# A change to a kernel

A Trainium2 kernel in raw Bass. Each change is traced through the code before it is run; then its result is given, and at the end why.

## The inputs

The reference program's inputs, by name, type and shape:

~~~text
x: float32 [4, 384, 64, 64]
L0_conv_ln_w: float32 [384]
L0_conv_ln_b: float32 [384]
L0_conv_in_proj_w: float32 [1536, 384]
L0_conv_conv_w: float32 [768, 1, 4]
L0_conv_conv_b: float32 [768]
L0_conv_x_proj_w: float32 [56, 768]
L0_conv_dt_w: float32 [768, 24]
L0_conv_dt_b: float32 [768]
L0_conv_A_log: float32 [768, 16]
L0_conv_D: float32 [768]
L0_conv_out_proj_w: float32 [384, 768]
L1_conv_qkv_w: float32 [1152, 384]
L1_conv_proj_w: float32 [384, 384]
L1_conv_proj_b: float32 [384]
~~~

## The kernel

This version passes the check below. Parts that the changes do not touch are left out, as marked.

~~~python
from contextlib import ExitStack
import numpy as np
import concourse.bass as bass
from concourse import mybir
F32 = mybir.dt.float32
ALU = mybir.AluOpType
ACT = mybir.ActivationFunctionType
AX = mybir.AxisListType
P = 128
NBATCH, DIM, L = 4, 384, 4096
NJ = DIM // P
CH = 512
CPB = L // CH
NCH = NBATCH * CPB
DIN = 2 * DIM
ND = DIN // P
NS = 16
RANK = DIM // 16
NT = CH // P
HALO = 3
GROUP_PARTS = 4
HEADS, HD, WIN = 8, DIM // 8, 64
HP = 64
NU = HEADS // 2
BY_POOL = (2, 5, 8, 11)
BY_DVE = tuple(n for n in range(NS) if n not in BY_POOL)
# ... lines 27 to 32 stand in the diff
def build(nc, x, ln_w, ln_b, w_in, conv_w, conv_b, w_x, w_dt, dt_b, a_log, d_skip, w_out,
          w_q, w_k, w_v, w_p, proj_b, out):
    xc_d = nc.dram_tensor("xc_spill", (NCH + 1, P, ND, CH), F32).ap()
    z_d = nc.dram_tensor("z_spill", (NCH + 1, P, ND, CH), F32).ap()
    bc_d = nc.dram_tensor("bc_spill", (NCH + 1, 2 * NS, CH), F32).ap()
    x1_d = nc.dram_tensor("x1", (NCH + 1, P, NJ, CH), F32).ap()
    with ExitStack() as ctx:
        ident = ctx.enter_context(nc.sbuf_tensor("ident", [P, P], F32))
        quarter = ctx.enter_context(nc.sbuf_tensor("quarter", [P, P], F32))
        mean_w = ctx.enter_context(nc.sbuf_tensor("mean_w", [P, P], F32))
        eps_col = ctx.enter_context(nc.sbuf_tensor("eps_col", [P, 1], F32))
        stats = ctx.enter_context(nc.sbuf_tensor("stats", [P, (NCH + 1) * NJ * 6], F32))
        gsc = ctx.enter_context(nc.sbuf_tensor("gsc", [P, NCH], F32))
        gbi = ctx.enter_context(nc.sbuf_tensor("gbi", [P, NCH], F32))
        input_statistics(nc, x, ident, quarter, mean_w, eps_col, stats)
        group_affine(nc, "in", stats, quarter, eps_col, gsc, gbi)
        scan_layer(nc, x, ln_w, ln_b, w_in, conv_w, conv_b, w_x, w_dt, dt_b, a_log, d_skip, w_out,
                   xc_d, z_d, bc_d, x1_d, ident, mean_w, eps_col, stats, gsc, gbi)
        group_affine(nc, "mid", stats, quarter, eps_col, gsc, gbi)
        attention_layer(nc, x1_d, w_q, w_k, w_v, w_p, proj_b, out, ident, gsc, gbi)
def input_statistics(nc, x, ident, quarter, mean_w, eps_col, stats):
    RX = 4
    with ExitStack() as ctx:
# ... lines 56 to 61 left out
        def _(sp):
            with sp.Fori(0, NCH // RX) as g:
# ... lines 64 to 67 left out
        def _(dve):
            dve.sem_inc(done, RX * NJ)
            nc.vector.memset(stats[:, 0:NJ * 6], 0.0)
            nc.vector.memset(eps_col[:], 1e-5)
            nc.vector.memset(mean_w[:], 1.0 / DIM)
            with dve.Fori(0, NCH // RX) as g:
                for r in range(RX):
                    dve.wait_ge(loaded[r], g * 16 + 16)
                    for j in range(NJ):
                        at = (g * RX + (r + 1)) * (NJ * 6) + j * 6
                        nc.vector.bn_stats(stats[:, bass.ds(at, 6)], xt[:, r, j, :]).then_inc(done, 1)
# ... lines 79 to 94 left out
def group_affine(nc, tag, stats, quarter, eps_col, gsc, gbi):
    with ExitStack() as ctx:
# ... lines 97 to 109 left out
        def _(dve):
            per = CPB * NJ * 6
            for b in range(NBATCH):
                s = stats[:, NJ * 6 + b * per:NJ * 6 + (b + 1) * per]
# ... lines 114 to 117 left out
            nc.vector.tensor_tensor(dev[:], mv[:, :, 0], pm[:, 0:NBATCH], ALU.subtract).then_inc(dv, 1)
            dve.wait_ge(dv, 6)
            nc.vector.tensor_tensor(sq[:], dev[:], dev[:], ALU.mult).then_inc(dv, 1)
            dve.wait_ge(dv, 7)
            nc.vector.tensor_tensor(sq[:], sq[:], mv[:, :, 1], ALU.add).then_inc(dv, 1)
            dve.wait_ge(ac, 2)
            nc.vector.scalar_tensor_tensor(out=bi[:], in0=pm[:, 0:NBATCH], scalar=-1.0, in1=rs[:],
                                           op0=ALU.mult, op1=ALU.mult).then_inc(dv, 1)
# ... lines 126 to 137 left out
        def _(act):
# ... lines 139 to 142 left out
            nc.scalar.activation(rs[:], rs[:], ACT.Exp, scale=-0.5).then_inc(ac, 1)
            act.wait_ge(ac, 2)
def scan_layer(nc, x, ln_w, ln_b, w_in, conv_w, conv_b, w_x, w_dt, dt_b, a_log, d_skip, w_out,
               xc_d, z_d, bc_d, x1_d, ident, mean_w, eps_col, stats, gsc, gbi):
    with ExitStack() as ctx:
        def sb(name, shape):
            return ctx.enter_context(nc.sbuf_tensor(name, shape, F32))
        def sem(name):
            return ctx.enter_context(nc.semaphore(name))
# ... lines 152 to 155 left out
        cw = sb("cw", [P, ND, HALO + 1])
        cb = sb("cb", [P, ND])
        dtb = sb("dtb", [P, ND])
        dsk = sb("dsk", [P, ND])
        neg_a = sb("neg_a", [P, ND, NS])
        lnw = sb("lnw", [P, NJ])
        lnb = sb("lnb", [P, NJ])
        in_b = sb("in_b", [P, 2 * ND])
        xs = sb("xs", [P, NJ, CH])
        xn = sb("xn", [P, NJ, CH])
        xb = sb("xb", [P, 2, HALO + CH])
        halo = sb("halo", [P, ND, HALO])
# ... lines 168 to 173 stand in the diff
        sp_w = sb("sp_w", [P, CH])
        sp_r = sb("sp_r", [P, CH])
        dt = sb("dt", [P, 2, CH])
        u = sb("u", [P, 2, CH])
        xj = sb("xj", [P, 2, CH])
        zj = sb("zj", [P, 2, CH])
        dx = sb("dx", [P, CH])
        bb = sb("bb", [P, NS, CH])
        cc = sb("cc", [P, NS, CH])
        dbx = sb("dbx", [P, RH, CH])
        h = sb("h", [P, RH, CH])
        hc = sb("hc", [P, RC, CH])
        state = sb("state", [P, ND, NS])
        yt_s = sb("yt_s", [P, CH])
        yg = sb("yg", [P, ND, CH])
        def bank(name):
            return ctx.enter_context(nc.psum_tensor(name, [P, 512], F32))
# ... lines 191 to 194 left out
        p_g = [bank("p_g0"), bank("p_g1")]
# ... lines 196 to 201 left out
        s_hcv = sem("hc_dve")
        s_hcg = sem("hc_pool")
        s_hcf = sem("hc_used")
# ... lines 205 to 216 left out
        s_res = sem("residual_done")
        s_stat = sem("stats_done")
        s_lna = sem("ln_act")
        s_lnm = sem("ln_mm")
        s_lnd = sem("ln_dve")
        s_im = sem("in_mm")
        s_iev = sem("in_copied")
        s_cv = sem("conv_done")
        s_si = sem("silu_done")
        s_xm = sem("x_mm")
        s_xd = sem("xd_done")
        s_rl = sem("residual_loaded")
        s_xl = sem("x_loaded")
        s_os = sem("x1_stored")
        s_xcs = [sem(f"xc_stored{k}") for k in range(3)]
        s_zs = [sem(f"z_stored{k}") for k in range(3)]
        s_bcs = sem("bc_stored")
        s_bl = [sem(f"b_loaded{q}") for q in range(4)]
        s_cl = [sem(f"c_loaded{q}") for q in range(4)]
        s_xjl = [sem("xj_loaded0"), sem("xj_loaded1")]
# ... lines 237 to 242 stand in the diff
                with eng.Fori(0, CPB - 1) as c:
                    body(b * CPB + c, "chunk", b)
                body(b * CPB + (CPB - 1), "last", b)
        @block.sync
        def _(sp):
            for dst, src in ((win, w_in), (wx, w_x), (wdt, w_dt), (wout, w_out), (cw, conv_w), (cb, conv_b),
                             (dtb, dt_b), (dsk, d_skip), (neg_a, a_log), (lnw, ln_w), (lnb, ln_b)):
                sp.dma_start(dst[:], src).then_inc(s_w, 16)
# ... lines 251 to 257 stand in the diff
                sp.dma_start(xc_d[q, :, 2 * k:2 * k + 2, :], xc[:, 2 * k:2 * k + 2, :]).then_inc(s_xcs[k], 16)
                sp.dma_start(z_d[q, :, 2 * k:2 * k + 2, :], zt[:]).then_inc(s_zs[k], 16)
            def store_bc(q):
                sp.wait_ge(s_xd, q + 1)
                sp.dma_start(bc_d[q], xd[32:64, :]).then_inc(s_bcs, 16)
            def load_b(q, k):
                src = bc_d[q, 4 * k:4 * k + 4, :].rearrange("(o n) t -> o n t", o=1).to_broadcast([P, 4, CH])
                sp.dma_start(bb[:, 4 * k:4 * k + 4, :], src).then_inc(s_bl[k], 16)
            def load_c(q, k):
                src = bc_d[q, NS + 4 * k:NS + 4 * k + 4, :].rearrange("(o n) t -> o n t", o=1).to_broadcast([P, 4, CH])
                sp.dma_start(cc[:, 4 * k:4 * k + 4, :], src).then_inc(s_cl[k], 16)
            def load_tile(i, d):
                m, r = i * ND + d, d % 2
                if not isinstance(m, int):
                    sp.compute_val(i * 16 + 16)
                    sp.compute_val(m + C_ONE)
                sp.wait_ge(s_gate, m + C_ONE)
                if d % 2 == 0:
                    sp.wait_ge(s_xcs[d // 2], i * 16 + 16)
# ... lines 277 to 283 stand in the diff
            sp.wait_ge(s_bcs, 16)
            for k in range(4):
                load_b(0, k)
                load_c(0, k)
            load_tile(0, 0)
            def body(i, kind, b):
                if kind == "image":
# ... lines 291 to 304 stand in the diff
                        store_bc(q)
                        load_tile(q, 0)
                        sp.wait_ge(s_bcs, q * 16 + 16)
                        for k in range(4):
                            e = i * (ND * NS) + 5 * NS + 4 * k + 4
                            sp.wait_ge(s_dbx, e + C_DBX)
                            load_b(q, k)
                            v = i * (ND * NDV) + 5 * NDV + sum(n < 4 * k + 4 for n in BY_DVE) + C_HCV
                            g = i * (ND * NPL) + 5 * NPL + sum(n < 4 * k + 4 for n in BY_POOL)
                            sp.compute_val(v)
                            sp.compute_val(g)
                            sp.wait_ge(s_hcv, v)
# ... lines 317 to 326 stand in the diff
            sp.wait_ge(s_xjl[0], (NCH * 3 + 1) * 16)
            sp.wait_ge(s_zjl[0], (NCH * 3 + 1) * 16 + C_ONE)
        @block.scalar
        def _(act):
            act.sem_inc(s_exp, C_EXP)
            act.sem_inc(s_jit, C_JIT)
            act.sem_inc(s_yts, C_ONE)
            act.preload_act_table_set(EXP_LN)
            act.wait_ge(s_w, 16 * 11)
            nc.scalar.activation(neg_a[:], neg_a[:], ACT.Exp).then_inc(s_prepa, 1)
            act.wait_ge(s_prepm, 1)
            nc.scalar.activation(in_b[:], p_dt[:, 0:2 * ND], ACT.Copy).then_inc(s_prepa, 1)
            act.wait_ge(s_prepa, 2)
            act.wait_ge(s_prep, 8)
            def scale(q, j):
                if j == 0:
                    act.wait_ge(s_xl, q * 16 + 16)
                    act.wait_ge(s_prep, 8)
                at = bass.ds(q % NCH, 1)
                nc.scalar.activation(xs[:, j, :], xs[:, j, :], ACT.Identity, scale=gsc[:, at],
# ... lines 347 to 373 stand in the diff
                    act.wait_ge(s_cv, q * 36 + 6 * t + 5)
                    nc.scalar.activation(xc[:, t, :], xc[:, t, :], ACT.Silu, bias=cb[:, t:t + 1]).then_inc(s_si, 1)
                act.wait_ge(s_iev, q * 12 + 4 * k + 4)
                nc.scalar.activation(zt[:], zt[:], ACT.Silu).then_inc(s_si, 1)
                act.preload_act_table_set(EXP_LN)
            def copy_xd(q):
                act.wait_ge(s_xm, q + 1)
                act.wait_ge(s_bcs, q * 16)
                act.wait_ge(s_dtm, q * ND)
                nc.scalar.activation(xd[:], p_g[1][0:64, :], ACT.Copy).then_inc(s_xd, 1)
            def softplus(i, d, step):
# ... lines 385 to 389 left out
                elif step == 1:
                    act.wait_ge(s_jit, m * 6 + 1 + C_JIT)
                    nc.scalar.activation(sp_e[:], sp_e[:], ACT.Exp, scale=-1.0).then_inc(s_jit, 1)
                elif step == 2:
                    nc.scalar.activation(sp_r[:], p_dt[:], ACT.Relu, bias=dtb[:, d:d + 1]).then_inc(s_jit, 1)
                elif step == 3:
                    act.wait_ge(s_xjl[r], (i * 3 + d // 2 + 1) * 16)
                    act.wait_ge(s_dxu, m)
                    nc.scalar.activation(dx[:], xj[:, r, :], ACT.Copy, scale=dsk[:, d:d + 1]).then_inc(s_jit, 1)
                elif step == 4:
                    act.wait_ge(s_dt, m * 4 + 1)
                    nc.scalar.activation(sp_l[:], sp_w[:], ACT.Ln).then_inc(s_jit, 1)
                else:
                    act.wait_ge(s_re, m + 1)
                    nc.scalar.activation(sp_e[:], sp_e[:], ACT.Square, scale=0.5 ** 0.5).then_inc(s_jit, 1)
            def copy_y(i, d):
                m = i * ND + d
                act.wait_ge(s_hcf, m * NS + C_HCF)
                act.wait_ge(s_yb, m + C_ONE)
                nc.scalar.activation(yt_s[:], p_yt[(d + 1) % 2][:], ACT.Copy).then_inc(s_yts, 1)
            def prepare(q):
                for j in range(NJ):
                    scale(q, j)
                for j in range(NJ):
                    square(q, j)
                ln_rstd(q)
                exp_rstd(q)
                for k in range(12):
                    copy_in(q, k)
                    if k % 4 == 3:
                        silu(q, k // 4)
                copy_xd(q)
            prepare(0)
            for s in range(6):
                softplus(0, 0, s)
            def body(i, kind, b):
                if kind == "image":
                    return
                q = i + 1
                for d in range(ND):
                    m = i * ND + d
                    for n in range(NS):
                        if n == 0:
                            act.wait_ge(s_dt, m * 4 + 4)
# ... lines 434 to 461 stand in the diff
        def _(dve):
            dve.sem_inc(s_scan, C_SCAN)
            dve.sem_inc(s_hcv, C_HCV)
            dve.sem_inc(s_res, C_RES)
            dve.sem_inc(s_gate, C_ONE)
            dve.sem_inc(s_state, C_ONE)
            nc.vector.memset(p_yt[1][:], 0.0).then_inc(s_prep, 1)
            nc.vector.memset(zj[:, 1, :], 0.0).then_inc(s_prep, 1)
            nc.vector.memset(yg[:], 0.0).then_inc(s_prep, 1)
            nc.vector.memset(halo[:], 0.0).then_inc(s_prep, 1)
            dve.wait_ge(s_w, 16 * 11)
            dve.wait_ge(s_prepa, 1)
            nc.vector.tensor_scalar(neg_a[:], neg_a[:], -1.0, None, ALU.mult).then_inc(s_prep, 1)
            dve.wait_ge(s_prepm, 1)
            for j in range(NJ):
                nc.vector.tensor_scalar(win[:, j, :], win[:, j, :], lnw[:, j:j + 1], None, ALU.mult)\
                    .then_inc(s_prep, 1)
            dve.wait_ge(s_prep, 8)
# ... lines 480 to 491 stand in the diff
                if step == 0:
# ... lines 493 to 499 stand in the diff
                    if t % 2 == 0:
                        dve.wait_ge(s_xcs[t // 2], q * 16)
                    nc.vector.tensor_scalar(xc[:, t, :], xb[:, r, 0:CH], cw[:, t, 0:1], None, ALU.mult)\
                        .then_inc(s_cv, 1)
                elif step < 5:
                    dve.wait_ge(s_cv, base + step)
                    nc.vector.scalar_tensor_tensor(out=xc[:, t, :], in0=xb[:, r, step - 1:step - 1 + CH],
                                                   scalar=cw[:, t, step - 1:step], in1=xc[:, t, :],
                                                   op0=ALU.mult, op1=ALU.add).then_inc(s_cv, 1)
                else:
                    nc.vector.tensor_copy(halo[:, t, :], xb[:, r, CH:CH + HALO]).then_inc(s_cv, 1)
            def clear_halo(q, b):
                dve.wait_ge(s_cv, q * 36)
                nc.vector.memset(halo[:], 0.0).then_inc(s_prep, 1)
                dve.wait_ge(s_prep, b * 2 + 10)
            def softplus(i, d, step):
                m = i * ND + d
                if step == 0:
                    dve.wait_ge(s_jit, m * 6 + 2 + C_JIT)
                    nc.vector.tensor_scalar(sp_w[:], sp_e[:], 1.0, None, ALU.add).then_inc(s_dt, 1)
                elif step == 1:
                    dve.wait_ge(s_jit, m * 6 + 5 + C_JIT)
                    nc.vector.scalar_tensor_tensor(out=sp_w[:], in0=sp_w[:], scalar=1.0, in1=sp_l[:],
                                                   op0=ALU.subtract, op1=ALU.subtract).then_inc(s_dt, 1)
                elif step == 2:
# ... lines 525 to 528 left out
                else:
                    dve.wait_ge(s_dt, m * 4 + 3)
                    dve.wait_ge(s_exp, m * NS)
                    dve.wait_ge(s_u, m)
                    nc.vector.tensor_tensor(dt[:, d % 2, :], sp_r[:], sp_w[:], ALU.subtract).then_inc(s_dt, 1)
            def gate(i, d):
                m, e, r = i * ND + d, (d - 1) % ND, (d + 1) % 2
                dve.wait_ge(s_yb, m + 1 + C_ONE)
                if d > 0:
                    dve.wait_ge(s_zjl[r], (i * 3 + e // 2 + 1) * 16 + C_ONE)
                else:
                    dve.wait_ge(s_zjl[r], i * (3 * 16) + C_ONE)
                if d == 1:
                    dve.wait_ge(s_om, i * NJ + NJ)
                nc.vector.tensor_tensor(yg[:, e, :], zj[:, r, :], p_yb[:], ALU.mult).then_inc(s_gate, 1)
            def residual(i, j):
# ... lines 545 to 555 stand in the diff
                dve.wait_ge(s_dbx, e + 1 + C_DBX)
                if (n - RH) % NS in BY_DVE:
                    back = BY_DVE.index((n - RH) % NS) + 1 - (NDV if n < RH else 0)
                    dve.wait_ge(s_hcv, m * NDV + back + C_HCV)
                else:
                    dve.wait_ge(s_hcg, m * NPL + BY_POOL.index(n - RH) + 1)
                dve.wait_ge(s_state, m * 4 + n // 4 + C_ONE)
                nc.vector.tensor_tensor_scan(h[:, n % RH, :], p_da[n % 2][:], dbx[:, n % RH, :],
                                             state[:, d, n:n + 1], ALU.mult, ALU.add).then_inc(s_scan, 1)
            def times_c(i, d, n):
# ... lines 566 to 572 stand in the diff
                dve.wait_ge(s_scan, (i * ND + d) * NS + 4 * k + 4 + C_SCAN)
                nc.vector.tensor_copy(state[:, d, 4 * k:4 * k + 4], h[:, :, CH - 1]).then_inc(s_state, 1)
            def prepare(q):
                for j in range(NJ):
                    centre(q, j)
                for j in range(NJ):
                    normalise(q, j)
                for t in range(ND):
                    for s in range(6):
                        conv(q, t, s)
            prepare(0)
            for s in range(4):
                softplus(0, 0, s)
            def body(i, kind, b):
                if kind == "image":
                    dve.wait_ge(s_state, i * (ND * 4) + C_ONE)
                    dve.wait_ge(s_scan, i * (ND * NS) + C_SCAN)
                    nc.vector.memset(state[:], 0.0).then_inc(s_prep, 1)
                    return
                dve.wait_ge(s_prep, b * 2 + 9)
                q = i + 1
                for d in range(ND):
                    for n in range(NS):
                        scan(i, d, n)
                        if n and n - 1 in BY_DVE:
# ... lines 598 to 623 stand in the diff
            for j in range(NJ):
                residual(NCH, j)
                statistics(NCH, j)
        @block.gpsimd
        def _(pool):
            pool.sem_inc(s_dbx, C_DBX)
            pool.sem_inc(s_u, C_U)
            def relu_e(i, d):
                m = i * ND + d
                pool.wait_ge(s_jit, m * 6 + 3 + C_JIT)
                nc.gpsimd.tensor_tensor(sp_r[:], sp_r[:], sp_e[:], ALU.add).then_inc(s_re, 1)
            def dt_x(i, d):
# ... lines 636 to 638 left out
                pool.wait_ge(s_dbx, m * NS)
                nc.gpsimd.tensor_tensor(u[:, r, :], dt[:, r, :], xj[:, r, :], ALU.mult).then_inc(s_u, 1)
            def times_b(i, d, n):
# ... lines 642 to 646 left out
                pool.wait_ge(s_scan, m * NS + n + 1)
                nc.gpsimd.tensor_tensor(dbx[:, n % RH, :], u[:, d % 2, :], bb[:, n, :], ALU.mult)\
                    .then_inc(s_dbx, 1)
            def times_c(i, d, n):
                e = (i * ND + d) * NS + n
# ... lines 652 to 655 left out
                nc.gpsimd.tensor_tensor(hc[:, n % RC, :], h[:, n % RH, :], cc[:, n, :], ALU.mult)\
# ... lines 657 to 659 left out
            def body(i, kind, b):
                if kind == "image":
                    return
                for d in range(ND):
                    for n in range(NS):
# ... lines 665 to 677 left out
        @block.tensor
        def _(pe):
            pe.sem_inc(s_hcf, C_HCF)
            pe.sem_inc(s_yb, C_ONE)
            pe.wait_ge(s_w, 16 * 11)
            for t in range(2 * ND):
                for j in range(NJ):
                    last = nc.tensor.matmul(p_dt[:, t:t + 1], win[:, j, t * P:(t + 1) * P], lnb[:, j:j + 1],
                                            start=j == 0, stop=j == NJ - 1)
            last.then_inc(s_prepm, 1)
            pe.wait_ge(s_prepa, 2)
# ... lines 689 to 695 stand in the diff
            def variance(q):
# ... lines 697 to 706 stand in the diff
                    pe.wait_ge(s_lna, q * 8 + 7)
                else:
                    pe.wait_ge(s_iev, q * 12 + k - 1)
                for j in range(NJ):
                    last = nc.tensor.matmul(p_g[(k + 1) % 2][:], win[:, j, t * P:(t + 1) * P], xn[:, j, :],
                                            start=j == 0, stop=j == NJ - 1)
                last.then_inc(s_im, 1)
            def project_x(q):
                pe.wait_ge(s_si, q * 9 + 8)
                pe.wait_ge(s_iev, q * 12 + 11)
                for t in range(ND):
                    last = nc.tensor.matmul(p_g[1][0:64, :], wx[:, t, :], xc[:, t, :], start=t == 0, stop=t == ND - 1)
                last.then_inc(s_xm, 1)
            def project_dt(i, d):
                m = i * ND + d
                if d == 0:
                    pe.wait_ge(s_xd, i + 1)
# ... lines 724 to 733 stand in the diff
                    pe.wait_ge(s_res, i * NJ + 1 + C_RES)
                for t in range(ND):
                    last = nc.tensor.matmul(p_g[j % 2][:], wout[:, t, j, :], yg[:, t, :],
                                            start=t == 0, stop=t == ND - 1)
                last.then_inc(s_om, 1)
            def add_skip(i, d):
                m = i * ND + d
                pe.wait_ge(s_jit, m * 6 + 4 + C_JIT)
                pe.wait_ge(s_yts, m + C_ONE)
                for b in range(NT):
                    last = nc.tensor.matmul(p_yt[d % 2][:, b * P:(b + 1) * P], dx[:, b * P:(b + 1) * P], ident[:],
                                            start=b == 0, stop=False, is_transpose=True, skip_group_check=True)
                last.then_inc(s_dxu, 1)
            def add_state(i, d, n):
                m = i * ND + d
                if n in BY_DVE:
                    pe.wait_ge(s_hcv, m * NDV + BY_DVE.index(n) + 1 + C_HCV)
                else:
                    pe.wait_ge(s_hcg, m * NPL + BY_POOL.index(n) + 1)
                for b in range(NT):
                    last = nc.tensor.matmul(p_yt[d % 2][:, b * P:(b + 1) * P], hc[:, n % RC, b * P:(b + 1) * P],
                                            ident[:], start=False, stop=n == NS - 1, is_transpose=True,
                                            skip_group_check=True)
                last.then_inc(s_hcf, 1)
            def turn_back(i, d):
# ... lines 759 to 761 left out
                for b in range(NT):
                    last = nc.tensor.matmul(p_yb[:, b * P:(b + 1) * P], yt_s[:, b * P:(b + 1) * P], ident[:],
                                            start=True, stop=True, is_transpose=True)
                last.then_inc(s_yb, 1)
            def prepare(q):
                mean(q)
                variance(q)
                for k in range(12):
                    project_in(q, k)
                project_x(q)
            prepare(0)
            project_dt(0, 0)
            def body(i, kind, b):
                if kind == "image":
                    return
                q = i + 1
# ... lines 778 to 794 stand in the diff
                                project_dt(i, d + 1)
                            else:
                                project_dt(q, 0)
                        add_state(i, d, n)
# ... lines 799 to 805 stand in the diff
            return ctx.enter_context(nc.sbuf_tensor(name, shape, F32))
        def sem(name):
            return ctx.enter_context(nc.semaphore(name))
        def bank(name, shape=(P, 512)):
            return ctx.enter_context(nc.psum_tensor(name, list(shape), F32))
        wq = sb("wq", [P, NJ, NU, P])
        wk = sb("wk", [P, NJ, NU, P])
        wv = sb("wv", [P, NJ, DIM])
        wp = sb("wp", [P, NU, NJ, P])
        pb = sb("pb", [P, NJ])
        x1s = sb("x1s", [P, 2, NJ, CH])
        xn = sb("axn", [P, 2, NJ, CH])
# ... lines 818 to 833 left out
        s_xl = [sem("a_x0"), sem("a_x1")]
        s_os = [sem("a_out0"), sem("a_out1")]
# ... lines 836 to 851 left out
        def pairs(eng, body):
            with eng.Fori(0, NCH // 2) as half:
# ... lines 854 to 856 left out
        def _(sp):
            for dst, src in ((wq, w_q), (wk, w_k), (wv, w_v), (wp, w_p), (pb, proj_b)):
                sp.dma_start(dst[:], src).then_inc(s_w, 16)
            for s in s_os:
                sp.sem_inc(s, C_ATT)
            sp.dma_start(x1s[:, 0], x1[1]).then_inc(s_xl[0], 16)
            def body(g, half, r):
                if r == 0:
                    sp.wait_ge(s_os[1], half * 16 + C_ATT)
                else:
                    sp.wait_ge(s_os[0], half * 16 + 16 + C_ATT)
                sp.dma_start(x1s[:, 1 - r], x1[(g + 1) % NCH + 1]).then_inc(s_xl[1 - r], 16)
                sp.wait_ge(s_pd, g * NJ + NJ + C_ATT)
                sp.dma_start(out[g], x1s[:, r]).then_inc(s_os[r], 16)
            pairs(sp, body)
            sp.wait_ge(s_os[0], NCH // 2 * 16 + C_ATT)
            sp.wait_ge(s_os[1], NCH // 2 * 16 + C_ATT)
            sp.wait_ge(s_xl[0], (NCH // 2 + 1) * 16)
        @block.scalar
        def _(act):
            act.sem_inc(s_ptc, C_ATT)
            def scale(g, r, loads):
                act.wait_ge(s_xl[r], loads)
                act.wait_ge(s_vm, g * NT - NT + C_ATT)
                act.wait_ge(s_zero, 1)
                at = bass.ds(g % NCH, 1)
                for j in range(NJ):
                    nc.scalar.activation(xn[:, r, j, :], x1s[:, r, j, :], ACT.Identity, scale=gsc[:, at],
                                         bias=gbi[:, at]).then_inc(s_xn, 1)
# ... lines 886 to 898 left out
            def exps(g, s):
                w = g * NT + s
                act.wait_ge(s_dv, w * 7 + 4 + C_ATT)
                nc.scalar.activation(pr[:, s % 2], pr[:, s % 2], ACT.Exp, scale=HD ** -0.5).then_inc(s_ex, 1)
# ... lines 903 to 908 left out
            scale(0, 0, 16)
            for k in range(8):
                copy_qk(0, 0, k)
            def body(g, half, r):
                scale(g + 1, 1 - r, half * 16 + (16 if r == 0 else 32))
# ... lines 914 to 923 left out
        def _(dve):
# ... lines 925 to 935 left out
            def maxima(g, s):
# ... lines 937 to 941 left out
                for a in range(2):
# ... lines 943 to 945 left out
                    nc.vector.tensor_tensor(pr[:, r, :, a, :], v, m, ALU.subtract).then_inc(s_dv, 1)
            def normalise(g, s):
                w, r = g * NT + s, s % 2
                dve.wait_ge(s_ex, w + 1)
                nc.vector.tensor_reduce(sm[:, r], pr[:, r], AX.X, ALU.add).then_inc(s_dv, 1)
                dve.wait_ge(s_dv, w * 7 + 5 + C_ATT)
                nc.vector.reciprocal(ri[:, r], sm[:, r]).then_inc(s_dv, 1)
                dve.wait_ge(s_dv, w * 7 + 6 + C_ATT)
                flat = pr[:, r].rearrange("p u a k -> p (u a) k")
                inv = ri[:, r].rearrange("p u (a o) -> p (u a) o", o=1).to_broadcast([P, HEADS, WIN])
                nc.vector.tensor_tensor(flat, flat, inv, ALU.mult).then_inc(s_dv, 1)
# ... lines 957 to 963 left out
            def add(g, r, j):
                dve.wait_ge(s_pm, g * NJ + j + 1 + C_ATT)
                nc.vector.scalar_tensor_tensor(out=x1s[:, r, j, :], in0=p_d[j % 2][:], scalar=pb[:, j:j + 1],
                                               in1=x1s[:, r, j, :], op0=ALU.add, op1=ALU.add).then_inc(s_pd, 1)
            def body(g, half, r):
                for s in range(NT):
# ... lines 970 to 973 left out
                    normalise(g, s)
                copy_o(g, r, NT - 1)
                for j in range(NJ):
                    add(g, r, j)
            pairs(dve, body)
        @block.tensor
        def _(pe):
# ... lines 981 to 984 left out
            def project_qk(g, r, k):
# ... lines 986 to 992 left out
                for j in range(NJ):
                    last = nc.tensor.matmul(p_d[k % 2][:], w[:, j, k % NU, :], xn[:, r, j, :],
                                            start=j == 0, stop=j == NJ - 1)
                last.then_inc(s_qk, 1)
            def values(g, r, s):
                w = g * NT + s
                pe.wait_ge(s_vcd, w * 2 + C_ATT)
                for j in range(NJ):
                    last = nc.tensor.matmul(p_v[:, 0:DIM], xn[:, r, j, s * P:(s + 1) * P], wv[:, j, :],
                                            start=j == 0, stop=j == NJ - 1)
                last.then_inc(s_vm, 1)
            def scores(g, r, s):
# ... lines 1005 to 1011 left out
                for a in range(2):
                    for uu in range(NU):
                        for c in range(2):
                            at = slice(s * P + c * WIN, s * P + (c + 1) * WIN)
                            last = nc.tensor.matmul(
# ... lines 1017 to 1019 left out
                last.then_inc(s_sm, 1)
            def turn(g, s):
# ... lines 1022 to 1024 left out
                for uu in range(NU):
                    last = nc.tensor.matmul(p_t[:, uu * P:(uu + 1) * P],
                                            pr[:, s % 2, uu].rearrange("p a k -> p (a k)"), ident[:],
                                            start=True, stop=True, is_transpose=True)
                last.then_inc(s_pt, 1)
            def weigh(g, s):
# ... lines 1031 to 1036 left out
                for a in range(2):
                    for uu in range(NU):
                        for c in range(2):
                            at = slice(uu * P + c * WIN, uu * P + (c + 1) * WIN)
                            last = nc.tensor.matmul(
                                p_o[a][64 * a:64 * a + 64, at], vs[64 * a:64 * a + 64, s % 2, c, uu, :],
                                pt[64 * a:64 * a + 64, uu, c * WIN:(c + 1) * WIN], start=True, stop=True)
                last.then_inc(s_om, 1)
            def project(g, r, j):
# ... lines 1046 to 1051 left out
                for uu in range(NU):
                    last = nc.tensor.matmul(p_d[j % 2][:], wp[:, uu, j, :], ot[:, r, uu, :],
                                            start=uu == 0, stop=uu == NU - 1)
                last.then_inc(s_pm, 1)
# ... lines 1056 to 1071 left out
def kernel(**inputs):
# ... lines 1073 to 1083 left out
    x = a["x"].reshape(NBATCH, P, NJ, CPB, CH).transpose(0, 3, 1, 2, 4).reshape(NCH, P, NJ, CH)
# ... lines 1085 to 1090 left out
    laid = {
# ... lines 1092 to 1095 left out
        "conv_w": tiles(a["conv_w"].reshape(DIN, HALO + 1)),
# ... lines 1097 to 1111 left out
    for name, v in laid.items():
        v = np.ascontiguousarray(v)
        arrays[f"in_{name}"] = v
        args[name] = nc.dram_tensor(f"in_{name}", v.shape, mybir.dt.from_np(v.dtype), kind="ExternalInput").ap()
    out = nc.dram_tensor("out_0", (NCH, P, NJ, CH), F32, kind="ExternalOutput").ap()
# ... lines 1117 to 1120 left out
~~~

## The check

Each version is built for the chip and then run in the instruction-level simulator with its race detector on. The run must end, and the outputs must be finite and agree with the reference within bounds. A version can fail by a data race, a semaphore race, a deadlock, NaN or inf, wrong values, a read of memory that it has not written, or a refusal by the build. The simulator fills memory that was never written with NaN and refuses most reads of bytes that still belong to an earlier tile.

## Change 1, to the kernel above

~~~diff
--- before.py
+++ after.py
@@ -27,6 +27,10 @@
 NDV, NPL = len(BY_DVE), len(BY_POOL)
 RH = 4
 RC = 8
+MEAN_AT, CENTRE_AT, OUT_AT, VAR_AT, NORM_AT = 5, 7, 7, NS + 4, NS + 9
+IN_AT, IN_STEP = 2 * NS - 4, 3
+CONV_AT = IN_AT + 4
+X_AT = IN_AT + 12 * IN_STEP + 7
 EXP_LN = "natural_log_exp_and_others"
 C_SCAN, C_HCV, C_HCF, C_DBX, C_EXP, C_U, C_RES, C_JIT, C_ONE = 4, 4, RC, NS, NS, 1, NJ, 6, 1
 C_ATT = 8
@@ -168,6 +172,7 @@
         xc = sb("xc", [P, ND, CH])
         zt = sb("zt", [P, 2, CH])
         rstd = zt[:, 0, :]
+        squares = [zt[:, 0, :], zt[:, 1, :], xb[:, 0, 0:CH]]
         xd = sb("xd", [64, CH])
         sp_e = sb("sp_e", [P, CH])
         sp_l = sb("sp_l", [P, CH])
@@ -237,6 +242,8 @@
         s_zjl = [sem("zj_loaded0"), sem("zj_loaded1")]
         block = ctx.enter_context(nc.Block())
         N_LOADS = 12
+        def in_tile(k):
+            return 2 * (k // 4) + k % 2, k % 4 >= 2
         def chunks(eng, body):
             with eng.Fori(0, NBATCH) as b:
                 body(b * CPB, "image", b)
@@ -251,7 +258,7 @@
             for s in s_zjl:
                 sp.sem_inc(s, C_ONE)
             def load_x(q, at):
-                sp.wait_ge(s_os, q * 16)
+                sp.wait_ge(s_lnd, q * 6)
                 sp.dma_start(xs[:], x[at]).then_inc(s_xl, 16)
             def store_silu(q, k):
                 sp.wait_ge(s_si, q * 9 + 3 * k + 3)
@@ -277,7 +284,8 @@
                     sp.wait_ge(s_zs[d // 2], i * 16 + 16)
                 sp.dma_start(xj[:, r, :], xc_d[i, :, d, :]).then_inc(s_xjl[r], 16)
                 sp.dma_start(zj[:, r, :], z_d[i, :, d, :]).then_inc(s_zjl[r], 16)
-            load_x(0, 0)
+            sp.dma_start(xs[:], x[0]).then_inc(s_xl, 16)
+            load_x(1, 1)
             for k in range(3):
                 store_silu(0, k)
             store_bc(0)
@@ -291,14 +299,16 @@
                     return
                 q = i + 1
                 for d in range(ND):
+                    if d == 0:
+                        sp.wait_ge(s_im, i * 12 + 12)
+                        sp.dma_start(xn[:], x[(i + (NCH - 1)) % NCH]).then_inc(s_rl, 16)
+                    if d == 1:
+                        sp.wait_ge(s_stat, i * NJ + NJ)
+                        sp.dma_start(x1_d[i], xn[:]).then_inc(s_os, 16)
+                    if d == 2:
+                        load_x(q + 1, (q + 1) % NCH)
                     if d < ND - 1:
                         load_tile(i, d + 1)
-                    if d == 0:
-                        sp.wait_ge(s_lnm, i * 2 + 2)
-                        sp.dma_start(xs[:], x[(i + (NCH - 1)) % NCH]).then_inc(s_rl, 16)
-                        sp.wait_ge(s_stat, i * NJ + NJ)
-                        sp.dma_start(x1_d[i], xs[:]).then_inc(s_os, 16)
-                        load_x(q, q % NCH)
                     if 2 <= d < 5:
                         store_silu(q, d - 2)
                     if d == 5:
@@ -317,10 +327,11 @@
                             sp.wait_ge(s_hcg, g)
                             load_c(q, k)
             chunks(sp, body)
-            sp.wait_ge(s_lnm, NCH * 2 + 2)
-            sp.dma_start(xs[:], x[NCH - 1]).then_inc(s_rl, 16)
+            sp.wait_ge(s_im, NCH * 12 + 12)
+            sp.dma_start(xn[:], x[NCH - 1]).then_inc(s_rl, 16)
             sp.wait_ge(s_stat, NCH * NJ + NJ)
-            sp.dma_start(x1_d[NCH], xs[:]).then_inc(s_os, 16)
+            sp.dma_start(x1_d[NCH], xn[:]).then_inc(s_os, 16)
+            sp.wait_ge(s_xl, (NCH + 2) * 16)
             sp.wait_ge(s_os, (NCH + 1) * 16)
             for s in s_xcs + s_zs + s_bl + s_cl:
                 sp.wait_ge(s, (NCH + 1) * 16)
@@ -347,27 +358,29 @@
                                      bias=gbi[:, at]).then_inc(s_lna, 1)
             def square(q, j):
                 act.wait_ge(s_lnd, q * 6 + j + 1)
-                nc.scalar.activation(xs[:, j, :], xn[:, j, :], ACT.Square).then_inc(s_lna, 1)
+                if j == 0:
+                    act.wait_ge(s_zs[2], q * 16)
+                    act.wait_ge(s_cv, q * 36)
+                nc.scalar.activation(squares[j], xs[:, j, :], ACT.Square).then_inc(s_lna, 1)
             def ln_rstd(q):
                 act.wait_ge(s_lnm, q * 2 + 2)
-                act.wait_ge(s_zs[2], q * 16)
                 nc.scalar.activation(rstd, p_g[0][:], ACT.Ln, bias=eps_col[:, 0:1]).then_inc(s_lna, 1)
             def exp_rstd(q):
                 act.wait_ge(s_lna, q * 8 + 7)
                 nc.scalar.activation(rstd, rstd, ACT.Exp, scale=-0.5).then_inc(s_lna, 1)
             def copy_in(q, k):
-                t = k // 2
+                t, is_z = in_tile(k)
                 act.wait_ge(s_im, q * 12 + k + 1)
-                if k % 2 == 0:
+                if not is_z:
                     act.wait_ge(s_cv, q * 36 + 6 * (t - 1) if t >= 2 else q * 36 + 0)
-                    nc.scalar.activation(xb[:, t % 2, HALO:], p_g[1][:], ACT.Identity,
+                    nc.scalar.activation(xb[:, t % 2, HALO:], p_g[(k + 1) % 2][:], ACT.Identity,
                                          bias=in_b[:, t:t + 1]).then_inc(s_iev, 1)
                 else:
                     if t == 0:
                         act.wait_ge(s_lnd, q * 6 + 6)
                     elif t % 2 == 0:
                         act.wait_ge(s_zs[t // 2 - 1], q * 16 + 16)
-                    nc.scalar.activation(zt[:, t % 2, :], p_g[0][:], ACT.Identity,
+                    nc.scalar.activation(zt[:, t % 2, :], p_g[(k + 1) % 2][:], ACT.Identity,
                                          bias=in_b[:, ND + t:ND + t + 1]).then_inc(s_iev, 1)
             def silu(q, k):
                 for t in (2 * k, 2 * k + 1):
@@ -434,28 +447,30 @@
                         act.wait_ge(s_scan, m * NS + n - 1 + C_SCAN)
                         nc.scalar.activation(p_da[n % 2][:], dt[:, d % 2, :], ACT.Exp,
                                              scale=neg_a[:, d, n:n + 1]).then_inc(s_exp, 1)
-                        if n == 2:
+                        if n == 3:
                             copy_y(i, d)
                         if 8 <= n < 14:
                             if d < ND - 1:
                                 softplus(i, d + 1, n - 8)
                             else:
                                 softplus(q, 0, n - 8)
-                        if d == 1:
-                            if n < 3:
-                                scale(q, n)
-                            if 6 <= n < 9:
-                                square(q, n - 6)
-                            if n == 12:
-                                ln_rstd(q)
-                            if n == 13:
-                                exp_rstd(q)
-                        if 2 <= d < 5 and n in (3, 5, 7, 9):
-                            copy_in(q, 4 * (d - 2) + (n - 3) // 2)
-                        if d == 5 and n == 5:
+                        g = d * NS + n
+                        if MEAN_AT - 2 < g <= MEAN_AT + 1:
+                            scale(q, g - MEAN_AT + 1)
+                        if CENTRE_AT + 4 <= g < CENTRE_AT + 7:
+                            square(q, g - CENTRE_AT - 4)
+                        if g == VAR_AT + 4:
+                            ln_rstd(q)
+                        if g == VAR_AT + 5:
+                            exp_rstd(q)
+                        k = g - IN_AT - 4
+                        if k % IN_STEP == 0 and 0 <= k // IN_STEP < 12:
+                            copy_in(q, k // IN_STEP)
+                        k = g - CONV_AT - 14
+                        if k % 12 == 0 and 0 <= k // 12 < 3:
+                            silu(q, k // 12)
+                        if g == X_AT + 7:
                             copy_xd(q)
-                    if 2 <= d < 5:
-                        silu(q, d - 2)
             chunks(act, body)
             copy_y(NCH, 0)
         @block.vector
@@ -480,12 +495,12 @@
             def centre(q, j):
                 if j == 0:
                     dve.wait_ge(s_lnm, q * 2 + 1)
-                    dve.wait_ge(s_im, q * 12)
-                nc.vector.tensor_tensor(xn[:, j, :], xs[:, j, :], p_g[1][:], ALU.subtract).then_inc(s_lnd, 1)
+                nc.vector.tensor_tensor(xs[:, j, :], xs[:, j, :], p_g[1][:], ALU.subtract).then_inc(s_lnd, 1)
             def normalise(q, j):
                 if j == 0:
                     dve.wait_ge(s_lna, q * 8 + 8)
-                nc.vector.tensor_tensor(xn[:, j, :], xn[:, j, :], rstd, ALU.mult).then_inc(s_lnd, 1)
+                    dve.wait_ge(s_os, q * 16)
+                nc.vector.tensor_tensor(xn[:, j, :], xs[:, j, :], rstd, ALU.mult).then_inc(s_lnd, 1)
             def conv(q, t, step):
                 r = t % 2
                 base = q * 36 + 6 * t
@@ -493,7 +508,7 @@
                     dve.wait_ge(s_cv, base)
                     nc.vector.tensor_copy(xb[:, r, 0:HALO], halo[:, t, :]).then_inc(s_cv, 1)
                 elif step == 1:
-                    dve.wait_ge(s_iev, q * 12 + 2 * t + 1)
+                    dve.wait_ge(s_iev, q * 12 + 4 * (t // 2) + t % 2 + 1)
                     dve.wait_ge(s_cv, base + 1)
                     if t == 0:
                         dve.wait_ge(s_xm, q)
@@ -545,11 +560,11 @@
                 dve.wait_ge(s_om, i * NJ + j + 1)
                 if j == 0:
                     dve.wait_ge(s_rl, i * 16 + 16)
-                nc.vector.tensor_tensor(xs[:, j, :], xs[:, j, :], p_g[j % 2][:], ALU.add).then_inc(s_res, 1)
+                nc.vector.tensor_tensor(xn[:, j, :], xn[:, j, :], p_g[j % 2][:], ALU.add).then_inc(s_res, 1)
             def statistics(i, j):
                 dve.wait_ge(s_res, i * NJ + j + 1 + C_RES)
                 dve.wait_ge(s_prep, 8)
-                nc.vector.bn_stats(stats[:, bass.ds(i * (NJ * 6) + j * 6, 6)], xs[:, j, :]).then_inc(s_stat, 1)
+                nc.vector.bn_stats(stats[:, bass.ds(i * (NJ * 6) + j * 6, 6)], xn[:, j, :]).then_inc(s_stat, 1)
             def scan(i, d, n):
                 m, e = i * ND + d, (i * ND + d) * NS + n
                 dve.wait_ge(s_exp, e + 1 + C_EXP)
@@ -566,7 +581,7 @@
                 e = (i * ND + d) * NS + n
                 dve.wait_ge(s_scan, e + 1 + C_SCAN)
                 dve.wait_ge(s_hcf, e + 1)
-                if n % 4 == 0 and d == 0:
+                if d == 0 and n == min(k for k in BY_DVE if k // 4 == n // 4):
                     dve.wait_ge(s_cl[n // 4], i * 16 + 16)
                 nc.vector.tensor_tensor(hc[:, n % RC, :], h[:, n % RH, :], cc[:, n, :], ALU.mult).then_inc(s_hcv, 1)
             def keep_state(i, d, k):
@@ -598,26 +613,26 @@
                             times_c(i, d, n - 1)
                         if n % 4 == 3:
                             keep_state(i, d, n // 4)
-                        if n == 4:
+                        if n == 6:
                             gate(i, d)
                         if n in (9, 13, 14, 15):
                             if d < ND - 1:
                                 softplus(i, d + 1, max(n - 12, 0))
                             else:
                                 softplus(q, 0, max(n - 12, 0))
-                        if d == 0 and n in (9, 12, 15):
-                            residual(i, n // 3 - 3)
-                            statistics(i, n // 3 - 3)
-                        if d == 1:
-                            if 5 <= n < 8:
-                                centre(q, n - 5)
-                            if n == 15:
-                                for j in range(NJ):
-                                    normalise(q, j)
-                                if kind == "last":
-                                    clear_halo(q, b)
-                        if 2 <= d < 5 and n >= 4:
-                            conv(q, 2 * (d - 2) + (n - 4) // 6, (n - 4) % 6)
+                        g = d * NS + n
+                        if g in (OUT_AT + 4, OUT_AT + 7, OUT_AT + 11):
+                            j = (g - OUT_AT) // 3 - 1
+                            residual(i, j)
+                            statistics(i, j)
+                        if CENTRE_AT <= g < CENTRE_AT + NJ:
+                            centre(q, g - CENTRE_AT)
+                        if NORM_AT <= g < NORM_AT + NJ:
+                            normalise(q, g - NORM_AT)
+                        if g == CONV_AT - 1 and kind == "last":
+                            clear_halo(q, b)
+                        if CONV_AT <= g < CONV_AT + 6 * ND:
+                            conv(q, (g - CONV_AT) // 6, (g - CONV_AT) % 6)
                     times_c(i, d, NS - 1)
             chunks(dve, body)
             gate(NCH, 0)
@@ -689,7 +704,7 @@
             pe.wait_ge(s_prep, 8)
             def mean(q):
                 pe.wait_ge(s_lna, q * 8 + 3)
-                pe.wait_ge(s_res, q * NJ + 2)
+                pe.wait_ge(s_xd, q)
                 for j in range(NJ):
                     last = nc.tensor.matmul(p_g[1][:], mean_w[:], xs[:, j, :], start=j == 0, stop=j == NJ - 1)
                 last.then_inc(s_lnm, 1)
@@ -697,10 +712,11 @@
                 pe.wait_ge(s_lna, q * 8 + 6)
                 pe.wait_ge(s_res, q * NJ + 3)
                 for j in range(NJ):
-                    last = nc.tensor.matmul(p_g[0][:], mean_w[:], xs[:, j, :], start=j == 0, stop=j == NJ - 1)
+                    last = nc.tensor.matmul(p_g[0][:], mean_w[:], squares[j], start=j == 0, stop=j == NJ - 1)
                 last.then_inc(s_lnm, 1)
             def project_in(q, k):
-                t = k // 2 + ND * (k % 2)
+                t, is_z = in_tile(k)
+                t += ND * is_z
                 if k == 0:
                     pe.wait_ge(s_lnd, q * 6 + 6)
                 elif k == 1:
@@ -724,10 +740,12 @@
                 pe.wait_ge(s_jit, m * 6 - 3 + C_JIT)
                 nc.tensor.matmul(p_dt[:], wdt[:, d * P:(d + 1) * P], xd[0:RANK, :], start=True, stop=True)\
                     .then_inc(s_dtm, 1)
-            def project_out(i, j):
+            def project_out(i, j, prepares=True):
                 if j == 0:
                     pe.wait_ge(s_gate, i * ND + 1 + C_ONE)
                     pe.wait_ge(s_iev, i * 12 + 12)
+                elif j == 1 and prepares:
+                    pe.wait_ge(s_lnd, i * 6 + 9)
                 elif j == 1:
                     pe.wait_ge(s_xd, i + 1)
                 else:
@@ -778,17 +796,19 @@
                 for d in range(ND):
                     add_skip(i, d)
                     for n in range(NS):
-                        if n == 3:
+                        g = d * NS + n
+                        if n == 4:
                             turn_back(i, d)
-                        if d == 0 and n in (6, 9, 12):
-                            project_out(i, n // 3 - 2)
-                        if d == 1 and n == 3:
+                        if g in (OUT_AT, OUT_AT + 3, OUT_AT + 6):
+                            project_out(i, (g - OUT_AT) // 3)
+                        if g == MEAN_AT:
                             mean(q)
-                        if d == 1 and n == 9:
+                        if g == VAR_AT:
                             variance(q)
-                        if 2 <= d < 5 and n in (1, 3, 5, 7):
-                            project_in(q, 4 * (d - 2) + n // 2)
-                        if d == 5 and n == 0:
+                        k = g - IN_AT
+                        if k % IN_STEP == 0 and 0 <= k // IN_STEP < 12:
+                            project_in(q, k // IN_STEP)
+                        if g == X_AT:
                             project_x(q)
                         if n == 6:
                             if d < ND - 1:
@@ -799,7 +819,7 @@
             chunks(pe, body)
             turn_back(NCH, 0)
             for j in range(NJ):
-                project_out(NCH, j)
+                project_out(NCH, j, prepares=False)
 def attention_layer(nc, x1, w_q, w_k, w_v, w_p, proj_b, out, ident, gsc, gbi):
     with ExitStack() as ctx:
         def sb(name, shape):
~~~

### Trace

1. Hunks in order.
- Constants: MEAN 5, CENTRE 7, OUT 7, VAR 20, NORM 25, IN 28, CONV 32, X 71; `g = d*16+n`, `q = i+1`.
- `squares` aliases `zt[:,0]`, `zt[:,1]`, `xb[:,0,0:CH]`.
- `in_tile`: order x0 x1 z0 z1 x2 x3 z2 z3 x4 x5 z4 z5.
- `load_x` is held on `s_lnd`; the prologue loads two chunks.
- SP body and tail: residual load and `x1_d` store use `xn`; `xs` is loaded a chunk earlier; final `s_xl` count.
- ACT: `square` writes `squares`; `copy_in` bank `(k+1)%2`; new schedule.
- DVE: `centre` in place, `normalise` held on `s_os`, `conv` index on `s_iev`, residual in `xn`, `s_cl` condition, new schedule.
- PE: `mean` held on `s_xd`, `variance` reads `squares`, `project_in` order, `project_out(1)` held on `s_lnd`, new schedule.

2. Positions in g.
- ACT: scale 4-6, square 11-13, ln 24, exp 25, `copy_in` 32+3k (32..65), silu 46/58/70, `copy_xd` 78.
- DVE: gate n=6, centre 7-9, residual 11/14/18 (j = 4//3-1, 7//3-1, 11//3-1 = 0, 1, 2), normalise 25-27, `clear_halo` 31, conv 32..67.
- PE: mean 5, out 7/10/13, variance 20, in 28+3k (28..61), x 71.
Increment order on `s_lna` (3 scale, 3 square, ln, exp) and on `s_lnd` (3 centre, 3 normalise) stays as the constants 8 and 6 assume.

3. `xs`. Can the early load overwrite live data? `load_x(q+1)` needs `s_lnd >= (q+1)*6`, the end of `normalise(q)`: 6 in the prologue, 12 at i=0, 198 at i=31. `square(q)` reads precede it through `s_lna >= q*8+8`, and `mean(q)` reads through centre's `s_lnm >= q*2+1`. `scale(q)` has passed `s_xl >= q*16+16` before the next load is issued, so one load is in flight. Loads total 2+32 = 34, matching `(NCH+2)*16`. Normalise reads centre's writes through the chain `s_lnd`, square, `s_lna`.

4. `xn`. The residual load needs `s_im >= i*12+12`, all of `project_in(i)`. The earlier store from `xn` is covered because `normalise(i)` passed `s_os >= i*16` and `project_in(i,0)` needs `s_lnd >= i*6+6`. The store needs `s_stat >= i*3+3`, and `normalise(q)` needs `s_os >= q*16`, which is i+1 stores, including store i. The removed `s_im` line in `centre` guarded `xn`, which centre no longer writes; normalise inherits the order by `s_im`, `s_rl`, `s_res`, `s_stat`, `s_os`. Tail: `s_im` 396 is 33×12, and stores total 33.

5. `squares`. Writers are the three `square` calls; `variance` reads after `s_lna >= q*8+6`. All are SBUF fp32 [128,512], a legal moving operand like `xs[:, j, :]`. The previous users are the z store of pair 2 (`s_zs[2] >= q*16`) and all convs of chunk i (`s_cv >= q*36`), both passed at j=0. This also replaces the line removed from `ln_rstd`. Does anything overwrite them before `variance` ends? `ln_rstd` passes `s_lnm >= q*2+2` before writing `zt[:,0]`, and every `copy_in(q, ·)` is issued later on ACT. On DVE, `conv(q,0,0)` writes `xb[:,0,0:3]` after normalise passed `s_lna >= q*8+8`, which lies behind that same `s_lnm` count. `rstd` survives until z0 is copied under `s_lnd >= q*6+6`.

6. Bank `p_g[1]`, per trip.
- `mean(q)` needs `s_xd >= q`; `copy_xd(i)` makes the count i+1 = q.
- `project_out(i,1)` needs `s_lnd >= i*6+9 = q*6+3`, the three centre reads.
- `project_in(q,0)` follows `variance`, whose `s_res >= q*3+3 = i*3+3+C_RES` covers all residuals of i; this also makes the removed `s_res` line in `mean` unnecessary for trip i-1.
- `project_x` needs `s_iev >= q*12+11`, the copy k=10 from bank 1.
- The tail has no centre, and `prepares=False` uses `s_xd >= 33`, which 33 copies reach.

7. Bank `p_g[0]`. `project_out(i,0)` needs `s_iev >= i*12+12` (k=11, bank 0). `project_out(i,2)` needs residual 0, `variance` needs residual 2, and k=1 needs `s_lna >= q*8+7`. For k≥2, `s_iev >= q*12+k-1` is copy k-2, the same bank. Producer and copier both use `(k+1)%2`, and the bias column `ND+t` matches `t += ND*is_z`.

8. Reordered copies. Conv tile t needs count `4*(t//2)+t%2+1` = 1, 2, 5, 6, 9, 10, which is k = 0, 1, 4, 5, 8, 9, the x tiles. `silu(q,k)` needs `4k+4`, both z copies of its pair. z2 (k=6) needs `s_zs[0]`, and z3 is issued after it on ACT; z4 and z5 do the same with `s_zs[1]`. x tile t≥2 needs `s_cv >= q*36+6(t-1)`, the end of conv t-2 on that slot.

9. Is there a cycle early in the trip?
- `copy_y` ACT 3, `turn_back` PE 4, gate DVE 6, out 0 at PE 7.
- `mean` at PE 5 needs scale at ACT 6, behind exp 6, which needs scan 4. `times_c(e)` needs only `add_state(e-8)` since C_HCF = 8, so DVE advances while PE is held.
- Centre 7-9 releases out 1 at PE 10; residual 11 releases out 2 at PE 13; residual 18 releases variance 20, then ln 24.
- Normalise at DVE 25 needs `exp_rstd` at ACT 25, whose exp needs scan 23, and the store at SP d=1, which needs statistics 18 and comes after `load_tile(i,1)` (gate 6).
Each dependency points to work already reachable.

10. Later in the trip.
- Conv step 1 at DVE 33/39/45/51/57/63 needs copies at ACT 32/35/44/47/56/59.
- Copies at 44/47/56/59 need convs ending at 37/43/49/55.
- Silu 46/58/70 needs conv counts reached at 42/54/66 and copies at 41/53/65.
- SP: `load_x` (DVE 27), `load_tile(i,3)` (gate 38), store 0 (silu 46) feeds copy 50; `load_tile(i,4)` (gate 54) is needed at ACT 59; store 1 (silu 58) feeds copy 62; `load_tile(i,5)` (gate 70) is needed at ACT 75.
- `project_x` 71, `copy_xd` 78 (`s_dtm` from PE 70), `project_dt(q,0)` 86.
The prologue also resolves: `load_x(1,1)` needs only `normalise(0)`, with `s_os >= 0`. Pool's loop, softplus step 0 and the waits of `turn_back` are left out.

11. Remaining places. The `s_cl` condition picks n = 0, 4, 9, 12, adding a wait for group 2 at the count `i*16+16` that the loads supply. `gate` at d=1 (g 22) rewrites `yg[:,0]` under `s_om >= i*3+3`, reached at PE 13. `add_skip(m+1)` still needs `copy_y(m)` through `s_yts`. Each `silu` ends with `preload_act_table_set(EXP_LN)`, so the exps after it have their set. No tensor, bank or semaphore is added.

12. Weighing. No unordered access, unreachable count or cycle appears in the printed lines, and the arithmetic is the same layer norm through different buffers. The riskiest new access is the square written into `xb[:,0,0:CH]`, closed before by `act.wait_ge(s_cv, q * 36)` and after by `dve.wait_ge(s_lna, q * 8 + 8)`. The remaining doubt lies in the omitted lines. The version is expected to pass.

Verdict before the run: it passes the check (chance of passing: 80 in 100).

### Result

The version passed the check.

## Why change 1 passed

A near version failed with a data race:

~~~text
RaceCondition: Single-core race (core 0)
READ(cc) without proper synchronization with prior op WRITE(cc) that updates c_loaded2 to 32, but this READ only waited on c_loaded2 >= 16. The prior op is SDMA packets on HWDGE queue of SP (qSPDynamicHW) engines 0,1,2,3,4,5,6,7,8,9,10,11,12,13,14,15 (#89 on engine 0).
Prior Instruction I-551 :  SP DMACopy out=[dt.float32@cc_set+4096:[[8192, 128], [1, 2048]], R64[SP_bcreg0_lo:SP_bcreg0_hi]] in=[dt.float32@bc_spill_set:R[SP_tmp_549][[0, 128], [1, 2048]], R64[SP_bcreg0_lo:SP_bcreg0_hi]] queue=qSPDynamicHW mode=Copy oob_is_err=True cce_op=AluOpType.bypass single_packet=False ant_dge_precooked=True  update:S[c_loaded2]+=16
[cut]
~~~

From that version to this one:

~~~diff
--- before.py
+++ after.py
@@ -582,5 +582,5 @@
                 dve.wait_ge(s_scan, e + 1 + C_SCAN)
                 dve.wait_ge(s_hcf, e + 1)
-                if n % 4 == 0 and d == 0:
+                if d == 0 and n == min(k for k in BY_DVE if k // 4 == n // 4):
                     dve.wait_ge(s_cl[n // 4], i * 16 + 16)
                 nc.vector.tensor_tensor(hc[:, n % RC, :], h[:, n % RH, :], cc[:, n, :], ALU.mult).then_inc(s_hcv, 1)
~~~

The change reorders the scan layer and moves buffers. The most fragile access is Vector's read of `cc` in `times_c`. `load_c(q, k)` refills `cc[:, 4k:4k+4, :]` and adds 16 to `s_cl[k]`. The DMA skill page states that only the full increment means the data has landed, so `s_cl[n // 4] >= i * 16 + 16` orders a reader after the refill.

Vector runs `times_c` only for `BY_DVE`, and `BY_POOL` holds 8. With `n % 4 == 0 and d == 0`, Vector waits at n = 0, 4 and 12, and never on `c_loaded2`. The passing line, `n == min(k for k in BY_DVE if k // 4 == n // 4)`, picks 0, 4, 9 and 12.

The near version's message fits. The write is at `cc_set+4096`, which is row 8 × 512, and spans 2048 elements, rows 8 to 11. It raises `c_loaded2` to 32, the refill for i = 1, while the read was ordered only to 16. The reader is cut from the message; it is likely Vector's `times_c(1, 0, 9)`.

The old condition also stands in the passing base kernel. What ordered the read there is not traced here. Pool's loop and the waits of `scan` are the same in the near version, so they alone do not explain the difference. One difference on Vector is `residual(i, 0)`, with its waits on `s_om` and `s_rl`: the base issues it at n = 9, before `times_c(i, 0, 9)`, and the changed kernel at g = 11, after it. Whether those waits ordered the read is not shown.

The trace in hindsight. Step 11 held the deciding fact: the condition "picks n = 0, 4, 9, 12, adding a wait for group 2". It filed this under remaining places, and step 12 ranked the square into `xb[:,0,0:CH]` as the riskiest access. The near version's race shows that the `s_cl` wait was needed in this version.

Steps 9 and 10 rested on left-out lines: the waits of `turn_back`, Pool's loop and softplus step 0. The pass settles those doubts for the simulator only; the chip is not run.

To carry over. When a loop's work is split between engines by an index set such as `BY_DVE` and `BY_POOL`, check each engine's wait on a grouped DMA semaphore against the indices that engine really runs. A condition like `n % 4 == 0` can fall on an index the engine never handles and leave that group without its own wait.
